# A change to a kernel

A Trainium2 kernel in raw Bass for eight cores. Each change is traced through the code before it is run; then its result is given, and at the end why.

## The inputs

From the reference program:

~~~python
kernel_name = 'mk_recurrent_d1_jaxref_2048_e7dc9e'
def setup_inputs(seed: int = 0):
    np.random.seed(seed)
    _w = jnp.asarray
    def _L0_attn_setup():
        import jax, jax.numpy as jnp
        import numpy as np
        import math
        DIM = 2048
        NUM_HEADS = 32
        HEAD_DIM = DIM // NUM_HEADS
        SEQ_LEN = 2048
        BATCH = 2
        ROPE_BASE = 10000.0
        def apply_rope(inputs, positions):
            head_dim = inputs.shape[-1]
            fraction = 2.0 * jnp.arange(head_dim // 2, dtype=inputs.dtype) / head_dim
            timescale = ROPE_BASE ** fraction
            sinusoid = positions[:, None] / timescale[None, None, :]
            sinusoid = sinusoid[..., None]
            sin = jnp.sin(sinusoid)
            cos = jnp.cos(sinusoid)
            first, second = jnp.split(inputs, 2, axis=-1)
            return jnp.concatenate([first * cos - second * sin, second * cos + first * sin], axis=-1)
        key = jax.random.key(seed)
        ks = jax.random.split(key, 9)
        s = 0.02
        inp = {'x': jax.random.normal(ks[0], (BATCH, SEQ_LEN, DIM), dtype=jnp.float32), 'wq_w': jax.random.normal(ks[1], (DIM, DIM), dtype=jnp.float32) * s, 'wq_b': jnp.zeros((DIM,), dtype=jnp.float32), 'wk_w': jax.random.normal(ks[2], (DIM, DIM), dtype=jnp.float32) * s, 'wk_b': jnp.zeros((DIM,), dtype=jnp.float32), 'wv_w': jax.random.normal(ks[3], (DIM, DIM), dtype=jnp.float32) * s, 'wv_b': jnp.zeros((DIM,), dtype=jnp.float32), 'wo_w': jax.random.normal(ks[4], (DIM, DIM), dtype=jnp.float32) * s, 'wo_b': jnp.zeros((DIM,), dtype=jnp.float32)}
        return inp
    _L0_attn_in = _L0_attn_setup()
    def _L0_ffn_setup():
        import jax, jax.numpy as jnp
        import numpy as np
        EPS = 1e-08
        def _quantize(w):
            gamma = jnp.mean(jnp.abs(w))
            return jnp.clip(jnp.round(w / (gamma + EPS)), -1.0, 1.0)
        def _bitlinear(x, w):
            return jnp.matmul(x, _quantize(w).T)
        key = jax.random.key(seed)
        k1, k2, k3, k4 = jax.random.split(key, 4)
        d, h = (2048, 5632)
        x = jax.random.normal(k1, (4, 2048, d), dtype=jnp.float32)
        w1 = jax.random.normal(k2, (h, d), dtype=jnp.float32)
        w2 = jax.random.normal(k3, (h, d), dtype=jnp.float32)
        w3 = jax.random.normal(k4, (d, h), dtype=jnp.float32)
        return {'x': x, 'w1': w1, 'w2': w2, 'w3': w3}
    _L0_ffn_in = _L0_ffn_setup()
    _d = {
        "L0_attn_x": _L0_attn_in["x"],
        "L0_attn_wq_w": _L0_attn_in["wq_w"],
        "L0_attn_wq_b": _L0_attn_in["wq_b"],
        "L0_attn_wk_w": _L0_attn_in["wk_w"],
        "L0_attn_wk_b": _L0_attn_in["wk_b"],
        "L0_attn_wv_w": _L0_attn_in["wv_w"],
        "L0_attn_wv_b": _L0_attn_in["wv_b"],
        "L0_attn_wo_w": _L0_attn_in["wo_w"],
        "L0_attn_wo_b": _L0_attn_in["wo_b"],
        "L0_ffn_w1": _L0_ffn_in["w1"],
        "L0_ffn_w2": _L0_ffn_in["w2"],
        "L0_ffn_w3": _L0_ffn_in["w3"],
    }
    _x0 = _d["L0_attn_x"]
    _d["L0_attn_x"] = jax.random.normal(jax.random.fold_in(jax.random.key(seed), 1), (8, 2048, 2048), dtype=_x0.dtype)
    del _x0
    return _d
~~~

## The kernel

This version passes the check below. Parts that the changes do not touch are left out, as marked.

~~~python
import contextlib
import numpy as np
import ml_dtypes
import concourse.bass as bass
import concourse.mybir as mybir
from concourse.bass_utils import run_bass_kernel_spmd
F32 = mybir.dt.float32
BF16 = mybir.dt.bfloat16
FP8 = mybir.dt.float8e4
AF = mybir.ActivationFunctionType
ALU = mybir.AluOpType
AX = mybir.AxisListType
L, D, H, NH = 2048, 2048, 5632, 32
LT, DT, HT, NP = L // 128, D // 128, H // 128, NH // 2
SPP = 20
NS = NP * SPP
NG = 2 * HT * 2
STEP = [(qb, kt0, kt0 == 0, kt0 + 2 == 4 * qb + 4) for qb in range(4) for kt0 in range(0, 4 * qb + 4, 2)]
BLOCK_END = {}
for _p in range(NP):
    for _i, _s in enumerate(STEP):
        if _s[3]:
            BLOCK_END[_p * SPP + _i] = 4 * _p + _s[0]
DIAG = [i for i in range(NS) if STEP[i % SPP][1] >= 4 * STEP[i % SPP][0]]
MASKS_TO = {s: n + 1 for n, s in enumerate(DIAG)}
RING, BANK, BEFORE = [], [], []
_last, _next = [-1, -1], 0
def _use(kind, p, a, bank):
    RING.append((kind, p, a))
    BANK.append(bank)
    BEFORE.append(-1)
    return len(RING) - 1
def _follow(r):
    BEFORE[r] = _last[BANK[r]]
    _last[BANK[r]] = r
def _item(kind, p, a, norm=None):
    global _next
    b, _next = _next, 1 - _next
    if norm is None:
        r = _use(kind, p, a, b)
        _follow(r)
        return [(r, 0, DT)]
    rn = _use(norm[0], norm[1], 0, 1 - b)
    r = _use(kind, p, a, b)
    _follow(r)
    _follow(rn)
    return [(r, 0, DT // 2), (rn, 0, 1), (r, DT // 2, DT)]
PRE = {}
for _lt in range(LT):
    PRE[_lt] = []
    if _lt >= 1 and _lt % 4 == 0:
        PRE[_lt] += _item("q", 0, _lt // 4 - 1) + _item("k", 0, _lt // 4 - 1)
    if 1 <= _lt <= 10:
        PRE[_lt] += _item("V", 0, _lt - 1)
PRE[LT - 1] += (_item("q", 0, 3) + _item("k", 0, 3) + _item("V", 0, 10, ("nq", 0)) + _item("V", 0, 11, ("nk", 0))
                + _item("V", 0, 12, ("b1", 0)) + _item("V", 0, 13, ("b2", 0)) + _item("V", 0, 14)
                + _item("V", 0, 15))
FILL = {s: [] for s in range(NS)}
ENDS = {s: [] for s in range(NS)}
for _p in range(NP - 1):
    _v = _p < 12
    _n, _g, _k = _p + 1, _p // 4 + 1, (_p % 4) * 4
    seq = [_item("q", _n, 0), _item("q", _n, 1), _item("q", _n, 2), _item("q", _n, 3), _item("k", _n, 0),
           _item("k", _n, 1, ("nq", _n)), _item("k", _n, 2), _item("k", _n, 3)]
    if _v:
        seq += [_item("V", _g, _k, ("nk", _n)), _item("V", _g, _k + 1, ("b1", _n)),
                _item("V", _g, _k + 2, ("b2", _n)), _item("V", _g, _k + 3)]
    _x = 0
    for _r, _a, _b in [piece for item in seq for piece in item]:
# ... lines 70 to 85 left out
def ends_of(pieces):
    return [r for r, a, b in pieces if b in (1, DT)]
NR = len(RING)
USE = {u: r for r, u in enumerate(RING)}
PIECE = {}
for _r, (_kind, _p, _a) in enumerate(RING):
    if _kind in "qk" and len(_kind) == 1:
        PIECE[_kind, _p, _a] = len(PIECE)
ROTS = {s: [] for s in range(NS + 4)}
for _s in range(NS):
    for _r in ENDS[_s]:
        if RING[_r][0] in ("q", "k"):
            ROTS[_s + 2].append(RING[_r])
GAM = {}
for _s in range(NS):
    if (_s // SPP) % 4 and _s % SPP not in (9, 13, 16, 17) and len(GAM) < NG:
        GAM[_s] = len(GAM)
assert len(GAM) == NG
EXTRA = {ht: [] for ht in range(HT)}
for _ht in range(21):
    EXTRA[_ht] = [("g3", j) for j in range(44 * _ht // 21, 44 * (_ht + 1) // 21)]
    EXTRA[_ht + 22] = [("w3", j) for j in range(44 * _ht // 21, 44 * (_ht + 1) // 21)]
STAGE = [("w1", 0), ("w2", 0)]
TILES_OF = {}
for _ht in range(HT):
    _n0 = len(STAGE)
    _e = EXTRA[_ht]
    if _ht + 1 < HT:
        STAGE += [("w1", _ht + 1)] + _e[:1] + [("w2", _ht + 1)] + _e[1:]
    TILES_OF[_ht] = list(range(_n0, len(STAGE)))
NQ_TO, NG3_TO = [], []
for _w, _j in STAGE:
    NQ_TO.append((NQ_TO[-1] if NQ_TO else 0) + (_w != "g3"))
    NG3_TO.append((NG3_TO[-1] if NG3_TO else 0) + (_w == "g3"))
STAGE_NO = {t: k for k, t in enumerate(STAGE)}
NSTAGE = len(STAGE)
def unit(it):
    return it + (it >= 88)
def build_nc():
    nc = bass.Bass("TRN2", target_bir_lowering=False, detect_race_conditions=False)
    def ext(name, sh, dt=F32):
        return nc.dram_tensor(name, sh, dt, kind="ExternalInput")
    def internal(name, sh, dt):
        return nc.dram_tensor(name, sh, dt, kind="Internal")
# ... lines 130 to 140 left out
    out_t = nc.dram_tensor("out", [L, D], F32, kind="ExternalOutput")
    ctx_d = internal("ctx_d", [NP * 128, L], BF16)
    sum_d = internal("sum_d", [2, 2048], F32)
# ... lines 144 to 147 left out
    def sem(name):
        return es.enter_context(nc.semaphore(name))
    def sems(name, n):
        return [sem(f"{name}{i}") for i in range(n)]
    def sb(name, sh, dt):
        return es.enter_context(nc.sbuf_tensor(name, sh, dt))
# ... lines 154 to 159 left out
    gacc = sb("gacc", [128, NG + HT], F32)
# ... lines 161 to 174 left out
    TOP = nc.sbuf_top
    BASE = TOP - 204800
    def at(name, sh, dt, off):
        return nc.alloc_sbuf_tensor_at(name, sh, dt, offset=BASE + off)
    nc.sbuf_top = BASE
    XNT = at("XNT", [128, DT * L], BF16, 0)
    VB = [at(f"VB{i}", [128, LT * 512], BF16, 65536 + i * 16384) for i in range(2)]
    WV = at("WV", [128, DT * 512], BF16, 98304)
    WQK = [at(f"WQK{i}", [128, 2 * DT * 128], BF16, 114688 + i * 8192) for i in range(2)]
    RAW = at("RAW", [128, 2 * L], BF16, 131072)
    SWP = at("SWP", [128, L], BF16, 139264)
    ROT0 = at("ROT0", [128, 2 * L], BF16, 143360)
    CTXO = [at(f"CTXO{i}", [128, 512], BF16, 151552 + i * 1024) for i in range(2)]
    ROT1 = at("ROT1", [128, 2 * L], BF16, 155648)
    ROT = [ROT0, ROT1]
    PB = [at(f"PB{i}", [128, 2048], BF16, 163840 + i * 4096) for i in range(2)]
    CTXS = [at(f"CTXS{i}", [128, 512], F32, o) for i, o in enumerate((172032, 174080, 153600))]
    SUMS = [at("SUMS0", [128, 512], F32, 176128), sums1]
    RB = at("RB", [128, 512], F32, 178176)
    GST = [at(f"GST{i}", [128, 1024], F32, 180224 + i * 4096) for i in range(2)]
    TAB = at("TAB", [128, 2 * L], BF16, 188416)
    SQ = [at(f"SQ{i}", [128, L], BF16, 196608 + i * 4096) for i in range(2)]
    XB = [at(f"XB{i}", [128, D], F32, o) for i, o in enumerate((81920, 90112, 155648, 163840, 180224))]
    XNB = [at(f"XNB{i}", [128, D], BF16, 172032 + i * 4096) for i in range(2)]
    LNJ = at("LNJ", [128, D], BF16, 151552)
    WO_PLACE = ([98304 + i * 4096 for i in range(4)] + [65536 + i * 4096 for i in range(4)]
                + [114688 + i * 4096 for i in range(4)] + [131072, 135168, 143360, 147456])
    WO = [at(f"WO{i}", [128, D], BF16, o) for i, o in enumerate(WO_PLACE)]
    BO = at("BO", [128, D], BF16, 139264)
    CTXL = [at(f"CTXL{i}", [128, NP * 256], BF16, o) for i, o in enumerate((188416, 81920, 90112))]
    SOUT = [at(f"SOUT{i}", [128, 1024], BF16, 196608 + i * 2048) for i in range(4)]
    W3R = at("W3R", [128, HT * D], FP8, 65536)
    WST = [at(f"WST{i}", [128, 2048], F32, 155648 + i * 8192) for i in range(3)]
    T8 = [at(f"T8_{i}", [128, 2 * DT * 128], FP8, 180224 + i * 4096) for i in range(2)]
    HIDS = [at(f"HIDS{i}", [128, 512], BF16, 188416 + i * 1024) for i in range(8)]
    SIG = [at(f"SIG{i}", [128, 512], BF16, 196608 + i * 1024) for i in range(4)]
    GJ = at("GJ", [128, 2048], BF16, 200704)
    HL = [at(f"HL{i}", [128, HT * 256], BF16, o) for i, o in enumerate((155648, 0, 22528))]
    XT = [at(f"XT{i}", [128, 1024], F32, 45056 + i * 4096) for i in range(4)]
    ST = [at(f"ST{i}", [128, 1024], BF16, 61440 + i * 2048) for i in range(2)]
    OT = [at(f"OT{i}", [128, 1024], F32, 180224 + i * 4096) for i in range(2)]
    GT = [at(f"GT{i}", [128, 1024], BF16, 196608 + i * 2048) for i in range(2)]
    def banks(group):
        with contextlib.ExitStack() as g:
            return [g.enter_context(nc.psum_tensor(n, sh, dt)) for n, sh, dt in group]
# ... lines 220 to 223 left out
    PSC, R = [psA, psB], [R0, R1]
    PP = banks([(f"PP{i}", [128, 1024], F32) for i in range(4)])
    POS = [PP[2], PP[0], PP[1]]
    l_cb, l_cf, l_bq, l_bv, l_bo, l_x = sem("l_cb"), sem("l_cf"), sem("l_bq"), sem("l_bv"), sem("l_bo"), sems("l_x", 5)
    l_wqk, l_wv, l_wo = sems("l_wqk", 2), sem("l_wv"), sem("l_wo")
    l_tab0, l_tab, l_swp, l_g = (sem("l_tab0"), sem("l_tab"), sems("l_swp", 4),
                                        sems("l_g", 2))
    l_ctx, l_st, l_hl, l_hlf = sems("l_ctx", 3), sems("l_st", 3), sems("l_hl", 3), sem("l_hlf")
    l_xt, l_s = sems("l_xt", 4), sems("l_s", 2)
    h_1, h_2, h_3, h_4 = sems("h_1", 2), sems("h_2", 2), sems("h_3", 2), sems("h_4", 2)
    s_ctx, s_s, s_hid, s_out = sems("s_ctx", 4), sems("s_s", 4), sems("s_hid", 8), sems("s_out", 2)
    p_tr, p_ring, p_s, p_pv, p_o, p_th = (sem("p_tr"), sem("p_ring"), sem("p_s"), sem("p_pv"), sem("p_o"),
                                          sem("p_th"))
    p_x1, p_up, p_dn = sem("p_x1"), sem("p_up"), sem("p_dn")
    a_st, a_sum, a_std, a_exp, a_sig, a_g3, a_g = (sem("a_st"), sem("a_sum"), sem("a_std"), sem("a_exp"),
                                                   sem("a_sig"), sem("a_g3"), sem("a_g"))
    v_init, v_nm, v_rs, v_xn, v_xnt = sem("v_init"), sem("v_nm"), sem("v_rs"), sem("v_xn"), sem("v_xnt")
    v_ring, v_sq, v_rm, v_rot, v_pr = sem("v_ring"), sem("v_sq"), sem("v_rm"), sem("v_rot"), sem("v_pr")
    v_mask, v_zero, v_cev, v_sev, v_ra, v_rcp, v_scl = (sem("v_mask"), sem("v_zero"), sem("v_cev"),
                                                        sem("v_sev"), sem("v_ra"), sem("v_rcp"), sem("v_scl"))
    v_gam, v_gs, v_th, v_oev, v_qg, v_q = (sem("v_gam"), sem("v_gs"), sem("v_th"), sem("v_oev"), sem("v_qg"),
                                           sem("v_q"))
    v_up, v_gm, v_out = sem("v_up"), sem("v_gm"), sem("v_out")
    o_rt = sem("o_rt")
    def rot_cols(m, lb):
        c = (m == "k") * L + lb * 512
        return slice(c, c + 512)
    def sync_program(e):
        def load_x(t):
            e.dma_start(out=XB[t % 5][:, :], in_=x_in.ap()[t * 128:(t + 1) * 128, :]).then_inc(l_x[t % 5], 16)
        def swaps(kind, p, lb):
            n = PIECE[kind, p, lb]
            e.wait_ge(v_ring, USE[kind, p, lb] + 1)
            if n >= 4:
                e.wait_ge(v_rot, n - 3)
            c = (n % 4) * 512
            for q in range(4):
                src = (q ^ 1) * 32
                e.dma_start(out=SWP[q * 32:q * 32 + 32, c:c + 512],
                            in_=RAW[src:src + 32, rot_cols(kind, lb)]).then_inc(l_swp[n % 4], 16)
        def load_tab(p):
            if p >= 1:
                e.wait_ge(v_rot, 8 * p)
            e.dma_start(out=TAB[:, :], in_=rope_in.ap()[p * 128:(p + 1) * 128, :]).then_inc(l_tab, 16)
        def block_steps(s):
            b = BLOCK_END.get(s - 3)
            if b is not None:
                e.wait_ge(v_sev, b + 1)
                e.dma_start(out=sum_d.ap()[b % 2:b % 2 + 1, :].rearrange("a (g c) -> (a g) c", g=4),
                            in_=bass.AP(SUMS[b % 2], 0, [[32 * 512, 4], [1, 512]])).then_inc(h_1[b % 2], 16)
            b = BLOCK_END.get(s - 4)
            if b is not None:
                e.wait_ge(h_1[b % 2], 16 * (b // 2 + 1))
                if b >= 2:
                    e.wait_ge(v_ra, b - 1)
                e.dma_start(out=bass.AP(rsm, (b % 2) * 16, [[32, 128], [4, 4], [1, 4]]),
                            in_=bass.AP(sum_d, (b % 2) * 2048, [[4, 128], [512, 4], [1, 4]])).then_inc(h_2[b % 2], 16)
            b = BLOCK_END.get(s - 7)
            if b is not None:
                e.wait_ge(v_rcp, b + 1)
                e.dma_start(out=bass.AP(rec_d, (b % 2) * 1024, [[4, 128], [512, 2], [1, 4]]),
                            in_=bass.AP(rec, (b % 2) * 8, [[16, 128], [4, 2], [1, 4]])).then_inc(h_3[b % 2], 16)
            b = BLOCK_END.get(s - 8)
            if b is not None:
                e.wait_ge(h_3[b % 2], 16 * (b // 2 + 1))
                if b >= 1:
                    e.wait_ge(v_scl, b)
                for h in range(2):
                    e.dma_start(out=RB[h * 64:h * 64 + 64, :],
                                in_=bass.AP(rec_d, (b % 2) * 1024 + h * 512, [[0, 64], [1, 512]])
                                ).then_inc(h_4[b % 2], 16)
            b = BLOCK_END.get(s - 11)
            if b is not None:
                e.wait_ge(v_scl, b + 1)
                p, qb = b // 4, b % 4
                e.dma_start(out=ctx_d.ap()[p * 128:(p + 1) * 128, qb * 512:(qb + 1) * 512],
                            in_=CTXO[b % 2][:, :]).then_inc(s_ctx[qb], 16)
        def load_ctx(c):
            e.wait_ge(s_ctx[c // 2], 16 * NP)
            if c == 0:
                e.wait_ge(v_rot, 8 * NP)
            elif c < 3:
                e.wait_ge(p_pv, NS)
            else:
                e.wait_ge(p_o, 4 * (c - 2))
            e.dma_start(out=bass.AP(CTXL[c % 3], 0, [[NP * 256, 128], [256, NP], [1, 256]]),
                        in_=bass.AP(ctx_d, c * 256, [[L, 128], [128 * L, NP], [1, 256]])).then_inc(l_ctx[c % 3], 16)
        def load_stage(k):
            if k >= 3:
                if STAGE[k - 3][0] == "g3":
                    e.wait_ge(a_g3, NG3_TO[k - 3])
                else:
                    e.wait_ge(v_q, NQ_TO[k - 3])
            what, j = STAGE[k]
            src = {"w1": w1_in, "w2": w2_in, "g3": w3_in, "w3": w3_in}[what]
            e.dma_start(out=WST[k % 3][:, :], in_=src.ap()[j * 128:(j + 1) * 128, :]).then_inc(l_st[k % 3], 16)
        for t in range(5):
            load_x(t)
        for lt in range(LT):
            if lt + 5 < LT:
                e.wait_ge(v_xn, lt + 1)
                load_x(lt + 5)
            if lt in (6, 10, 14):
# ... lines 327 to 331 left out
        for s in range(NS + 1):
# ... lines 333 to 336 left out
            if s % SPP == SPP - 1 and s // SPP + 2 < NP:
                load_tab(s // SPP + 2)
            if s == NS - 1:
                load_ctx(0)
        for k in range(32):
            if k >= 1:
                block_steps(NS + k)
            if k == 1:
                load_ctx(1)
                load_ctx(2)
            if k == 3:
                e.wait_ge(p_s, 2 * NS)
                load_stage(0)
                load_stage(1)
            if k == 9:
                e.wait_ge(v_scl, 4 * NP)
                load_stage(2)
            if k >= 4 and k % 4 == 0 and k // 4 + 2 < 8:
                load_ctx(k // 4 + 2)
        for k in range(3, NSTAGE):
            load_stage(k)
        def hid_stored(ht_end, lb):
            for b in (lb, lb + 4):
                last = max(i for i in range(lb, 4 * ht_end, 4) if i % 8 == b)
                e.wait_ge(s_hid[b], 16 * (last // 8 + 1))
        def load_hl(j, h0, h1, signal):
            e.dma_start(out=HL[j % 3][:, h0 * 256:h1 * 256],
                        in_=hid_d.ap()[j * 128:(j + 1) * 128, h0 * 256:h1 * 256]).then_inc(signal, 16)
# ... lines 365 to 389 left out
    def act_program(e):
# ... lines 391 to 393 left out
        def total(t):
            e.wait_ge(l_x[t % 5], 16 * (t // 5 + 1))
            if t >= 1:
                e.wait_ge(a_sum, t)
            if t >= 2:
                e.wait_ge(a_st, t - 1)
            e.activation(LNJ[:, :], XB[t % 5][:, :], AF.Copy, accum_out=st[:, 6 * t:6 * t + 1]).then_inc(a_sum, 1)
# ... lines 401 to 413 left out
        for s in range(NS):
            p = s // SPP
            qb, kt0, first, last = STEP[s % SPP]
            if s % SPP == 0:
                e.wait_ge(v_ring, USE["b2", p, 0] + 1)
            if s >= 2:
                e.wait_ge(p_pv, s - 1)
# ... lines 421 to 458 left out
    def pe_program(e):
        def ring_use(r, a, b):
            kind, p, n = RING[r]
            bank = R[BANK[r]]
            if a == 0:
                if BEFORE[r] >= 0:
                    e.wait_ge(v_ring, BEFORE[r] + 1)
                if kind == "q" and n == 0:
                    e.wait_ge(l_wqk[p % 2], 32 * (p // 2 + 1))
                if kind == "V" and n == 0:
                    e.wait_ge(l_wv, 32 * (p + 1))
            if kind in ("q", "k"):
# ... lines 471 to 475 left out
                if b == DT:
                    t.then_inc(p_ring, 1)
            elif kind == "V":
                for dt in range(a, b):
                    t = e.matmul(bank[:, :], XNT[:, dt * L + n * 128:dt * L + n * 128 + 128],
                                 WV[:, dt * 512:(dt + 1) * 512], start=(dt == 0), stop=(dt == DT - 1))
                if b == DT:
                    t.then_inc(p_ring, 1)
            elif kind in ("nq", "nk"):
                m = kind[1]
                e.wait_ge(v_sq, PIECE[m, p, 3] + 1)
                for lb in range(4):
                    t = e.matmul(bank[lb * 32:lb * 32 + 32, :], blk,
                                 SQ[m == "k"][:, lb * 512:(lb + 1) * 512], start=True, stop=True)
                t.then_inc(p_ring, 1)
            elif kind == "b1":
                e.wait_ge(l_cf, 16)
                e.wait_ge(v_ring, USE["nk", p, 0] + 1)
                for i in range(2):
                    t = e.matmul(bank[0:1, i * 128:(i + 1) * 128], nmx[:, i:i + 1], ident_f,
                                 start=True, stop=True)
                t.then_inc(p_ring, 1)
            else:
                e.wait_ge(o_rt, p + 1)
                e.matmul(bank[:, 0:2], ones_f[0:1, :], rt[:, :], start=True, stop=True).then_inc(p_ring, 1)
        def scores(s):
            p = s // SPP
            qb, kt0, first, last = STEP[s % SPP]
            rt_ = ROT[p % 2]
# ... lines 505 to 518 left out
        def context(s):
# ... lines 520 to 525 left out
            if first:
                if qb == 0:
                    e.wait_ge(v_zero, p + 1)
                    e.wait_ge(v_ring, USE["V", p // 4, 15] + 1)
                if s >= 1:
                    e.wait_ge(v_cev, 4 * p + qb)
# ... lines 532 to 551 left out
        for lt in range(LT):
            e.wait_ge(v_xn, lt + 1)
            for hf in range(2):
                if lt >= 2:
# ... lines 556 to 574 left out
        def out_item(n):
            lt, nh = n // 2, n % 2
            if n == 0:
                e.wait_ge(v_ring, NR)
                e.wait_ge(l_wo, 16 * 16)
            elif n < 3:
                e.wait_ge(a_exp, 2 * NS)
            else:
                e.wait_ge(v_oev, n - 2)
# ... lines 584 to 594 left out
        for n in range(1, 32):
            out_item(n)
            if n == 3:
                e.wait_ge(v_gs, 2)
                e.wait_ge(v_sev, 4 * NP)
                e.matmul(SM[:, 0:2], ones_f, gs[:, 0:2], start=True, stop=True).then_inc(p_th, 1)
        for it in range(4 * HT):
            ht, lb = it // 4, it % 4
            if it == 88:
                e.wait_ge(v_gs, 3)
                e.wait_ge(v_up, 88 - 3)
                e.matmul(PP[88 % 4][:, 0:1], ones_f, gs[:, 2:3], start=True, stop=True).then_inc(p_up, 1)
            u = unit(it)
            if it < 4:
# ... lines 609 to 612 left out
            for w in range(2):
                if lb == 0:
                    e.wait_ge(v_q, NQ_TO[STAGE_NO["w1" if w == 0 else "w2", ht]])
                for dt in range(DT):
                    c = w * 2048 + dt * 128
                    t = e.matmul(PP[u % 4][:, w * 512:(w + 1) * 512], T8[ht % 2][:, c:c + 128],
                                 XNT[:, dt * L + lb * 512:dt * L + lb * 512 + 512],
                                 start=(dt == 0), stop=(dt == DT - 1))
                t.then_inc(p_up if w else p_x1, 1)
        e.wait_ge(v_up, 4 * HT + 1)
        for n in range(32):
# ... lines 624 to 632 left out
            def product(h, q):
                o = h * D + nh * 1024 + q * 512
                return e.matmul(PP[n % 4][:, q * 512:(q + 1) * 512],
                                HL[j % 3][:, h * 256 + (lt % 2) * 128:h * 256 + (lt % 2) * 128 + 128],
                                W3R[:, o:o + 512], start=(h == 0), stop=(h == HT - 1))
# ... lines 638 to 647 left out
    def dve_program(e):
        e.memset(eps[:, :], 1e-5).then_inc(v_init, 1)
        e.memset(half[:, :], 0.5).then_inc(v_init, 1)
        def mean(t):
            c = 6 * t
            e.wait_ge(a_sum, t + 1)
            e.tensor_scalar(st[:, c + 1:c + 2], st[:, c:c + 1], -1.0 / D, None, ALU.mult).then_inc(v_nm, 1)
        def normalise(t):
            c = 6 * t
            e.wait_ge(a_std, t + 1)
            e.reciprocal(st[:, c + 4:c + 5], st[:, c + 3:c + 4]).then_inc(v_rs, 1)
            e.wait_ge(v_rs, 2 * t + 1)
            e.tensor_tensor(st[:, c + 5:c + 6], st[:, c + 1:c + 2], st[:, c + 4:c + 5], ALU.mult).then_inc(v_rs, 1)
            e.wait_ge(v_rs, 2 * t + 2)
            if t >= 2:
                e.wait_ge(p_tr, 2 * (t - 1))
            e.tensor_scalar(XNB[t % 2][:, :], XB[t % 5][:, :], st[:, c + 4:c + 5], st[:, c + 5:c + 6],
                            ALU.mult, ALU.add).then_inc(v_xn, 1)
        def turned(t):
            for hf in range(2):
                e.wait_ge(p_tr, 2 * t + hf + 1)
                dst = bass.AP(XNT, hf * 8 * L + t * 128, [[DT * L, 128], [L, 8], [1, 128]])
                src = bass.AP(pT[2 * (t % 2) + hf], 0, [[1024, 128], [128, 8], [1, 128]])
                e.tensor_copy(dst, src).then_inc(v_xnt, 1)
        def ring_out(r):
            kind, p, n = RING[r]
            bank = R[BANK[r]]
            e.wait_ge(p_ring, r + 1)
            if kind in ("q", "k"):
                b = (kind == "k") * NP + p
                if p == 0:
                    e.wait_ge(l_bq, 16)
                if p >= 1:
                    e.wait_ge(v_rot, PIECE[kind, p - 1, n] + 1)
                e.tensor_scalar(RAW[:, rot_cols(kind, n)], bank[:, :], bqk[:, b:b + 1], None, ALU.add
                                ).then_inc(v_ring, 1)
                e.wait_ge(v_ring, r + 1)
                e.tensor_tensor(SQ[kind == "k"][:, n * 512:(n + 1) * 512], RAW[:, rot_cols(kind, n)],
                                RAW[:, rot_cols(kind, n)], ALU.mult).then_inc(v_sq, 1)
            elif kind == "V":
                if n == 0:
                    e.wait_ge(l_bv, 16 * (p + 1))
                    if p == 1:
                        e.wait_ge(v_xn, LT)
                    if p >= 2:
                        e.wait_ge(p_pv, 4 * SPP * (p - 1))
                e.tensor_tensor(VB[p % 2][:, n * 512:(n + 1) * 512], bank[:, :], bv[p % 2][:, :],
                                ALU.add).then_inc(v_ring, 1)
            elif kind in ("nq", "nk"):
                i = int(kind == "nk")
                e.tensor_reduce(nmx[:, i:i + 1], bank[:, :], AX.X, ALU.max).then_inc(v_ring, 1)
            elif kind == "b1":
                e.tensor_reduce(mx[:, :], bass.AP(bank, 0, [[512, 1], [128, 2], [16, 2], [32, 4]]),
                                AX.X, ALU.max).then_inc(v_ring, 1)
                e.wait_ge(v_ring, r + 1)
                e.tensor_tensor(pr[:, :], mx[:, 0:2], mx[:, 2:4], ALU.mult).then_inc(v_pr, 1)
            else:
                if p >= 2:
                    e.wait_ge(a_exp, 2 * SPP * (p - 1))
                g = 2 * (p % 2)
                e.tensor_scalar(negm[:, g:g + 2], bank[:, 0:2], -0.125, None, ALU.mult).then_inc(v_ring, 1)
        def rotate(kind, p, lb):
            n = PIECE[kind, p, lb]
            c = (n % 4) * 512
            cols = rot_cols(kind, lb)
            if lb == 0 and p >= 2:
                e.wait_ge(p_s, 2 * SPP * (p - 1))
            if p == 0:
                e.wait_ge(l_tab0, 16)
            else:
                e.wait_ge(l_tab, 16 * p)
            e.wait_ge(l_swp[n % 4], 64 * (n // 4 + 1))
            e.tensor_tensor(ROT[p % 2][:, cols], RAW[:, cols], TAB[:, lb * 512:(lb + 1) * 512], ALU.mult
                            ).then_inc(v_rm, 1)
            e.tensor_tensor(SWP[:, c:c + 512], SWP[:, c:c + 512], TAB[:, L + lb * 512:L + (lb + 1) * 512],
                            ALU.mult).then_inc(v_rm, 1)
            e.wait_ge(v_rm, 2 * n + 2)
            e.tensor_tensor(ROT[p % 2][:, cols], ROT[p % 2][:, cols], SWP[:, c:c + 512], ALU.add
                            ).then_inc(v_rot, 1)
        def block_steps(s):
            b = BLOCK_END.get(s - 10)
            if b is not None:
                e.wait_ge(h_4[b % 2], 32 * (b // 2 + 1))
                if b >= 2:
                    q = b - 2
                    e.wait_ge(s_ctx[q % 4], 16 * (q // 4 + 1))
                e.tensor_tensor(CTXO[b % 2][:, :], CTXS[b % 3][:, :], RB[:, :], ALU.mult).then_inc(v_scl, 1)
            b = BLOCK_END.get(s - 2)
            if b is not None:
                e.wait_ge(p_pv, s - 1)
                if b >= 3:
                    e.wait_ge(v_scl, b - 2)
                e.tensor_copy(CTXS[b % 3][:, :], CX[:, :]).then_inc(v_cev, 1)
                if b >= 2:
                    e.wait_ge(h_1[b % 2], 16 * (b // 2))
                e.tensor_copy(SUMS[b % 2][:, :], SM[:, :]).then_inc(v_sev, 1)
            b = BLOCK_END.get(s - 6)
            if b is not None:
                e.wait_ge(h_2[b % 2], 16 * (b // 2 + 1))
                if b >= 2:
                    e.wait_ge(h_3[b % 2], 16 * (b // 2))
                o = (b % 2) * 8
                e.tensor_tensor(bass.AP(rec, o, [[16, 128], [4, 2], [1, 4]]),
                                bass.AP(rsm, 2 * o, [[32, 128], [8, 2], [1, 4]]),
                                bass.AP(rsm, 2 * o + 4, [[32, 128], [8, 2], [1, 4]]), ALU.add).then_inc(v_ra, 1)
                e.wait_ge(v_ra, b + 1)
                e.reciprocal(rec[:, o:o + 8], rec[:, o:o + 8]).then_inc(v_rcp, 1)
        def mask(s):
            qb, kt0, first, last = STEP[s % SPP]
            d0 = (kt0 - 4 * qb) * 128
            e.wait_ge(a_exp, 2 * s + 2)
            if qb == 0 and first:
                z = bass.AP(PB[s % 2], 512, [[2048, 128], [1024, 2], [1, 128]])
                e.memset(z, 0.0).then_inc(v_zero, 1)
            if s == 0:
                e.wait_ge(l_cb, 16)
            m = bass.AP(PB[s % 2], d0, [[2048, 128], [1024, 2], [640, 2], [1, 128]])
            tri = bass.AP(cb, tri_o, [[320, 128], [0, 2], [0, 2], [1, 128]])
            e.tensor_tensor(m, m, tri, ALU.mult).then_inc(v_mask, 1)
        def quantise(k):
            what, j = STAGE[k]
            n = NQ_TO[k]
            mi = {"w1": 0, "w2": 1, "w3": 2}[what]
            if what == "w3":
                dst = W3R[:, j * D:(j + 1) * D]
            else:
                dst = T8[j % 2][:, mi * 2048:(mi + 1) * 2048]
                if j >= 2:
                    e.wait_ge(p_up, unit(4 * (j - 2) + 3) + 1)
            e.wait_ge(l_st[k % 3], 16 * (k // 3 + 1))
            e.tensor_scalar(dst, WST[k % 3][:, :], th[:, mi:mi + 1], None, ALU.is_ge, saturate=False
                            ).then_inc(v_qg, 1)
            e.wait_ge(v_qg, n)
            e.scalar_tensor_tensor(dst, WST[k % 3][:, :], nth[:, mi:mi + 1], dst, ALU.is_le, ALU.subtract,
                                   saturate=False).then_inc(v_q, 1)
        def threshold(src, mi, w):
            e.tensor_scalar(th[:, mi:mi + w], src, 0.5 / (H * D), 0.5e-8, ALU.mult, ALU.add).then_inc(v_th, 1)
            e.wait_ge(v_th, 1 + 2 * (mi // 2))
            e.tensor_scalar(nth[:, mi:mi + w], th[:, mi:mi + w], -1.0, None, ALU.mult).then_inc(v_th, 1)
        mean(0)
        for t in range(LT):
            if t + 1 < LT:
                mean(t + 1)
            normalise(t)
            if t >= 1:
                turned(t - 1)
                for r in ends_of(PRE[t - 1]):
                    ring_out(r)
            if t in (7, 11, 15):
                rotate("q", 0, (t - 7) // 4)
                rotate("k", 0, (t - 7) // 4)
        turned(LT - 1)
        late = ends_of(PRE[LT - 1])
        for r in late[:4]:
            ring_out(r)
        rotate("q", 0, 3)
        ring_out(late[4])
        rotate("k", 0, 3)
        for r in late[5:]:
            ring_out(r)
        for s in range(NS):
# ... lines 809 to 811 left out
            if s in MASKS_TO:
                mask(s)
            for piece in ROTS[s]:
                rotate(*piece)
            if s in GAM:
                c = GAM[s]
                e.wait_ge(l_g[c % 2], 16 * (c // 2 + 1))
                e.tensor_reduce(gacc[:, c:c + 1], GST[c % 2][:, :], AX.X, ALU.add, apply_absolute_value=True
                                ).then_inc(v_gam, 1)
        e.wait_ge(l_bo, 16)
        for n in range(32):
            nh = n % 2
            block_steps(NS + n)
            e.wait_ge(p_o, n + 1)
            if n >= 4:
                e.wait_ge(s_s[n % 4], 16 * (n // 4))
            e.tensor_tensor(SOUT[n % 4][:, :], POS[n % 3][:, :], BO[:, nh * 1024:(nh + 1) * 1024], ALU.add
                            ).then_inc(v_oev, 1)
            if n == 2:
                e.wait_ge(v_gam, NG)
                for i in range(2):
                    e.tensor_reduce(gs[:, i:i + 1], gacc[:, i * 2 * HT:(i + 1) * 2 * HT], AX.X, ALU.add
                                    ).then_inc(v_gs, 1)
            if n == 5:
                e.wait_ge(p_th, 1)
                threshold(SM[:, 0:2], 0, 2)
                e.wait_ge(v_th, 2)
            if n in (10, 12):
                quantise((n - 10) // 2)
        for ht in range(HT):
            tiles = [k for k in TILES_OF[ht] if STAGE[k][0] != "g3"]
            for lb in range(4):
                it = 4 * ht + lb
                if it == 88:
                    e.wait_ge(p_up, 89)
# ... lines 847 to 849 left out
                u = unit(it)
                for k in tiles[lb:lb + 1] if lb < 3 else tiles[3:]:
                    if ht == 22 and lb == 0:
                        e.wait_ge(p_o, 32)
                    quantise(k)
# ... lines 855 to 860 left out
            if ht == 21:
                e.wait_ge(a_g3, HT)
                e.tensor_reduce(gs[:, 2:3], gacc[:, NG:NG + HT], AX.X, ALU.add).then_inc(v_gs, 1)
        for n in range(33):
            w = 1024 if n < 31 else 512
# ... lines 866 to 877 left out
    def pool_program(e):
        def load_wqk(p):
            for m in range(2):
                w = m * DT * 128
                e.dma_start(out=WQK[p % 2][:, w:w + DT * 128],
                            in_=wqk_in.ap()[p * 128:(p + 1) * 128, w:w + DT * 128]).then_inc(l_wqk[p % 2], 16)
        def load_wv(g):
            e.dma_start(out=bv[g % 2][:, :], in_=bass.AP(bv_in, g * 512, [[0, 128], [1, 512]])).then_inc(l_bv, 16)
            for hf in range(2):
                e.dma_start(out=WV[:, hf * 4096:(hf + 1) * 4096],
                            in_=wv_in.ap()[g * 128:(g + 1) * 128, hf * 4096:(hf + 1) * 4096]).then_inc(l_wv, 16)
        def load_wo(p):
            e.dma_start(out=WO[p][:, :], in_=wo_in.ap()[p * 128:(p + 1) * 128, :]).then_inc(l_wo, 16)
        def root(p):
            e.wait_ge(v_pr, p + 1)
            if p == 0:
                e.wait_ge(v_init, 2)
            else:
                e.wait_ge(p_ring, USE["b2", p - 1, 0] + 1)
            e.tensor_tensor(rt[:, :], pr[:, :], half[:, :], ALU.pow).then_inc(o_rt, 1)
        def load_g(c):
            if c >= 2:
                e.wait_ge(v_gam, c - 1)
            src = (w1_in, w2_in)[c // (2 * HT)]
            r = (c % (2 * HT)) // 2
            e.dma_start(out=GST[c % 2][:, :],
                        in_=src.ap()[r * 128:(r + 1) * 128, (c % 2) * 1024:(c % 2) * 1024 + 1024]
                        ).then_inc(l_g[c % 2], 16)
        load_wv(0)
        load_wqk(0)
        e.dma_start(out=TAB[:, :], in_=rope_in.ap()[0:128, :]).then_inc(l_tab0, 16)
        e.wait_ge(v_xn, 8)
        load_wqk(1)
        root(0)
        for s in range(NS):
            p = s // SPP
            if s % SPP == 0:
                if p + 2 < NP:
                    e.wait_ge(p_ring, USE["k", p, 3] + 1)
                    load_wqk(p + 2)
                if p % 4 == 0 and p // 4 + 1 < 4:
                    e.wait_ge(p_ring, USE["V", p // 4, 15] + 1)
                    load_wv(p // 4 + 1)
                if p == 12:
                    e.wait_ge(p_ring, USE["V", 3, 15] + 1)
                    for i in range(4):
                        load_wo(i)
                    e.wait_ge(p_pv, 12 * SPP)
                    for i in range(4, 8):
                        load_wo(i)
                if p == 15:
                    e.wait_ge(p_ring, NR)
                    for i in range(8, 12):
                        load_wo(i)
                    e.wait_ge(v_rot, 8 * NP)
                    e.wait_ge(p_s, 2 * 15 * SPP)
                    for i in range(12, 16):
                        load_wo(i)
                    e.dma_start(out=BO[:, :], in_=bass.AP(bo_in, 0, [[0, 128], [1, D]])).then_inc(l_bo, 16)
            if s == SPP - 4:
                e.wait_ge(p_tr, 2 * LT)
                load_g(0)
                load_g(1)
            for r in ENDS[s]:
                if RING[r][0] == "b1":
                    root(RING[r][1])
            if s in GAM and GAM[s] + 2 < NG:
                load_g(GAM[s] + 2)
        for it in range(4 * HT):
            ht, lb = it // 4, it % 4
            e.wait_ge(v_up, unit(it) + 1)
            e.dma_start(out=bass.AP(hid_d, 2 * lb * 128 * HT * 256 + ht * 256,
                                    [[HT * 256, 128], [128 * HT * 256, 2], [1, 256]]),
                        in_=bass.AP(HIDS[it % 8], 0, [[512, 128], [256, 2], [1, 256]])).then_inc(s_hid[it % 8], 16)
# ... lines 952 to 991 left out
    def f(a):
        return np.asarray(a, np.float32)
    def c(a, *sh):
        return np.ascontiguousarray(a).reshape(*sh)
# ... lines 996 to 1011 left out
def kernel(L0_attn_x, L0_attn_wq_w, L0_attn_wq_b, L0_attn_wk_w, L0_attn_wk_b,
           L0_attn_wv_w, L0_attn_wv_b, L0_attn_wo_w, L0_attn_wo_b,
           L0_ffn_w1, L0_ffn_w2, L0_ffn_w3):
    nc = build_nc()
    in_maps = make_in_maps(L0_attn_x, L0_attn_wq_w, L0_attn_wq_b, L0_attn_wk_w, L0_attn_wk_b,
                           L0_attn_wv_w, L0_attn_wv_b, L0_attn_wo_w, L0_attn_wo_b,
                           L0_ffn_w1, L0_ffn_w2, L0_ffn_w3, 8)
    res = run_bass_kernel_spmd(nc, in_maps, core_ids=list(range(8)))
    return np.stack([np.asarray(res.results[b]["out"], np.float32) for b in range(8)])
~~~

## The check

Each version is built for the chip and then run in the instruction-level simulator with its race detector on. The run must end, and the outputs must be finite and agree with the reference within bounds. A version can fail by a data race, a semaphore race, a deadlock, NaN or inf, wrong values, a read of memory that it has not written, or a refusal by the build. The simulator fills memory that was never written with NaN and refuses most reads of bytes that still belong to an earlier tile.

## Change 1, to the kernel above

~~~diff
--- before.py
+++ after.py
@@ -50,8 +50,8 @@
     PRE[_lt] = []
     if _lt >= 1 and _lt % 4 == 0:
         PRE[_lt] += _item("q", 0, _lt // 4 - 1) + _item("k", 0, _lt // 4 - 1)
-    if 1 <= _lt <= 10:
-        PRE[_lt] += _item("V", 0, _lt - 1)
+    if 5 <= _lt <= 14:
+        PRE[_lt] += _item("V", 0, _lt - 5)
 PRE[LT - 1] += (_item("q", 0, 3) + _item("k", 0, 3) + _item("V", 0, 10, ("nq", 0)) + _item("V", 0, 11, ("nk", 0))
                 + _item("V", 0, 12, ("b1", 0)) + _item("V", 0, 13, ("b2", 0)) + _item("V", 0, 14)
                 + _item("V", 0, 15))
@@ -97,9 +97,10 @@
         if RING[_r][0] in ("q", "k"):
             ROTS[_s + 2].append(RING[_r])
 GAM = {}
-for _s in range(NS):
-    if (_s // SPP) % 4 and _s % SPP not in (9, 13, 16, 17) and len(GAM) < NG:
-        GAM[_s] = len(GAM)
+for _p in range(NP):
+    _n = {0: 4, 4: 7, 8: 7, 12: 8, 15: 8}.get(_p, 13 if _p != 1 else 12)
+    for _k in range(_n):
+        GAM[_p * SPP + (_k * 20 + 10) // _n if _p else 16 + _k] = len(GAM)
 assert len(GAM) == NG
 EXTRA = {ht: [] for ht in range(HT)}
 for _ht in range(21):
@@ -191,7 +192,7 @@
     CTXS = [at(f"CTXS{i}", [128, 512], F32, o) for i, o in enumerate((172032, 174080, 153600))]
     SUMS = [at("SUMS0", [128, 512], F32, 176128), sums1]
     RB = at("RB", [128, 512], F32, 178176)
-    GST = [at(f"GST{i}", [128, 1024], F32, 180224 + i * 4096) for i in range(2)]
+    GST = [at(f"GST{i}", [128, 1024], F32, o) for i, o in enumerate((180224, 184320, 200704))]
     TAB = at("TAB", [128, 2 * L], BF16, 188416)
     SQ = [at(f"SQ{i}", [128, L], BF16, 196608 + i * 4096) for i in range(2)]
     XB = [at(f"XB{i}", [128, D], F32, o) for i, o in enumerate((81920, 90112, 155648, 163840, 180224))]
@@ -227,7 +228,7 @@
     l_cb, l_cf, l_bq, l_bv, l_bo, l_x = sem("l_cb"), sem("l_cf"), sem("l_bq"), sem("l_bv"), sem("l_bo"), sems("l_x", 5)
     l_wqk, l_wv, l_wo = sems("l_wqk", 2), sem("l_wv"), sem("l_wo")
     l_tab0, l_tab, l_swp, l_g = (sem("l_tab0"), sem("l_tab"), sems("l_swp", 4),
-                                        sems("l_g", 2))
+                                        sems("l_g", 3))
     l_ctx, l_st, l_hl, l_hlf = sems("l_ctx", 3), sems("l_st", 3), sems("l_hl", 3), sem("l_hlf")
     l_xt, l_s = sems("l_xt", 4), sems("l_s", 2)
     h_1, h_2, h_3, h_4 = sems("h_1", 2), sems("h_2", 2), sems("h_3", 2), sems("h_4", 2)
@@ -278,12 +279,12 @@
                     e.wait_ge(v_ra, b - 1)
                 e.dma_start(out=bass.AP(rsm, (b % 2) * 16, [[32, 128], [4, 4], [1, 4]]),
                             in_=bass.AP(sum_d, (b % 2) * 2048, [[4, 128], [512, 4], [1, 4]])).then_inc(h_2[b % 2], 16)
-            b = BLOCK_END.get(s - 7)
+            b = BLOCK_END.get(s - 9)
             if b is not None:
                 e.wait_ge(v_rcp, b + 1)
                 e.dma_start(out=bass.AP(rec_d, (b % 2) * 1024, [[4, 128], [512, 2], [1, 4]]),
                             in_=bass.AP(rec, (b % 2) * 8, [[16, 128], [4, 2], [1, 4]])).then_inc(h_3[b % 2], 16)
-            b = BLOCK_END.get(s - 8)
+            b = BLOCK_END.get(s - 10)
             if b is not None:
                 e.wait_ge(h_3[b % 2], 16 * (b // 2 + 1))
                 if b >= 1:
@@ -292,7 +293,7 @@
                     e.dma_start(out=RB[h * 64:h * 64 + 64, :],
                                 in_=bass.AP(rec_d, (b % 2) * 1024 + h * 512, [[0, 64], [1, 512]])
                                 ).then_inc(h_4[b % 2], 16)
-            b = BLOCK_END.get(s - 11)
+            b = BLOCK_END.get(s - 14)
             if b is not None:
                 e.wait_ge(v_scl, b + 1)
                 p, qb = b // 4, b % 4
@@ -348,7 +349,7 @@
                 e.wait_ge(p_s, 2 * NS)
                 load_stage(0)
                 load_stage(1)
-            if k == 9:
+            if k == 17:
                 e.wait_ge(v_scl, 4 * NP)
                 load_stage(2)
             if k >= 4 and k % 4 == 0 and k // 4 + 2 < 8:
@@ -484,9 +485,10 @@
             elif kind in ("nq", "nk"):
                 m = kind[1]
                 e.wait_ge(v_sq, PIECE[m, p, 3] + 1)
+                sq = SQ[m == "k" and p == 0]
                 for lb in range(4):
                     t = e.matmul(bank[lb * 32:lb * 32 + 32, :], blk,
-                                 SQ[m == "k"][:, lb * 512:(lb + 1) * 512], start=True, stop=True)
+                                 sq[:, lb * 512:(lb + 1) * 512], start=True, stop=True)
                 t.then_inc(p_ring, 1)
             elif kind == "b1":
                 e.wait_ge(l_cf, 16)
@@ -669,6 +671,11 @@
                 dst = bass.AP(XNT, hf * 8 * L + t * 128, [[DT * L, 128], [L, 8], [1, 128]])
                 src = bass.AP(pT[2 * (t % 2) + hf], 0, [[1024, 128], [128, 8], [1, 128]])
                 e.tensor_copy(dst, src).then_inc(v_xnt, 1)
+        def square(kind, p, n):
+            e.wait_ge(v_ring, USE[kind, p, n] + 1)
+            sq = SQ[kind == "k" and p == 0]
+            e.tensor_tensor(sq[:, n * 512:(n + 1) * 512], RAW[:, rot_cols(kind, n)],
+                            RAW[:, rot_cols(kind, n)], ALU.mult).then_inc(v_sq, 1)
         def ring_out(r):
             kind, p, n = RING[r]
             bank = R[BANK[r]]
@@ -681,9 +688,8 @@
                     e.wait_ge(v_rot, PIECE[kind, p - 1, n] + 1)
                 e.tensor_scalar(RAW[:, rot_cols(kind, n)], bank[:, :], bqk[:, b:b + 1], None, ALU.add
                                 ).then_inc(v_ring, 1)
-                e.wait_ge(v_ring, r + 1)
-                e.tensor_tensor(SQ[kind == "k"][:, n * 512:(n + 1) * 512], RAW[:, rot_cols(kind, n)],
-                                RAW[:, rot_cols(kind, n)], ALU.mult).then_inc(v_sq, 1)
+                if p == 0 or (kind, n) != ("k", 0):
+                    square(kind, p, n)
             elif kind == "V":
                 if n == 0:
                     e.wait_ge(l_bv, 16 * (p + 1))
@@ -696,6 +702,8 @@
             elif kind in ("nq", "nk"):
                 i = int(kind == "nk")
                 e.tensor_reduce(nmx[:, i:i + 1], bank[:, :], AX.X, ALU.max).then_inc(v_ring, 1)
+                if kind == "nq" and p >= 1:
+                    square("k", p, 0)
             elif kind == "b1":
                 e.tensor_reduce(mx[:, :], bass.AP(bank, 0, [[512, 1], [128, 2], [16, 2], [32, 4]]),
                                 AX.X, ALU.max).then_inc(v_ring, 1)
@@ -725,7 +733,7 @@
             e.tensor_tensor(ROT[p % 2][:, cols], ROT[p % 2][:, cols], SWP[:, c:c + 512], ALU.add
                             ).then_inc(v_rot, 1)
         def block_steps(s):
-            b = BLOCK_END.get(s - 10)
+            b = BLOCK_END.get(s - 13)
             if b is not None:
                 e.wait_ge(h_4[b % 2], 32 * (b // 2 + 1))
                 if b >= 2:
@@ -741,7 +749,7 @@
                 if b >= 2:
                     e.wait_ge(h_1[b % 2], 16 * (b // 2))
                 e.tensor_copy(SUMS[b % 2][:, :], SM[:, :]).then_inc(v_sev, 1)
-            b = BLOCK_END.get(s - 6)
+            b = BLOCK_END.get(s - 8)
             if b is not None:
                 e.wait_ge(h_2[b % 2], 16 * (b // 2 + 1))
                 if b >= 2:
@@ -793,9 +801,9 @@
                 turned(t - 1)
                 for r in ends_of(PRE[t - 1]):
                     ring_out(r)
-            if t in (7, 11, 15):
-                rotate("q", 0, (t - 7) // 4)
-                rotate("k", 0, (t - 7) // 4)
+            if t in (11, 13, 15):
+                rotate("q", 0, (t - 11) // 2)
+                rotate("k", 0, (t - 11) // 2)
         turned(LT - 1)
         late = ends_of(PRE[LT - 1])
         for r in late[:4]:
@@ -815,8 +823,8 @@
                 rotate(*piece)
             if s in GAM:
                 c = GAM[s]
-                e.wait_ge(l_g[c % 2], 16 * (c // 2 + 1))
-                e.tensor_reduce(gacc[:, c:c + 1], GST[c % 2][:, :], AX.X, ALU.add, apply_absolute_value=True
+                e.wait_ge(l_g[c % 3], 16 * (c // 3 + 1))
+                e.tensor_reduce(gacc[:, c:c + 1], GST[c % 3][:, :], AX.X, ALU.add, apply_absolute_value=True
                                 ).then_inc(v_gam, 1)
         e.wait_ge(l_bo, 16)
         for n in range(32):
@@ -836,8 +844,8 @@
                 e.wait_ge(p_th, 1)
                 threshold(SM[:, 0:2], 0, 2)
                 e.wait_ge(v_th, 2)
-            if n in (10, 12):
-                quantise((n - 10) // 2)
+            if n in (16, 18):
+                quantise((n - 16) // 2)
         for ht in range(HT):
             tiles = [k for k in TILES_OF[ht] if STAGE[k][0] != "g3"]
             for lb in range(4):
@@ -896,17 +904,19 @@
                 e.wait_ge(p_ring, USE["b2", p - 1, 0] + 1)
             e.tensor_tensor(rt[:, :], pr[:, :], half[:, :], ALU.pow).then_inc(o_rt, 1)
         def load_g(c):
-            if c >= 2:
-                e.wait_ge(v_gam, c - 1)
+            if c >= 3:
+                e.wait_ge(v_gam, c - 2)
             src = (w1_in, w2_in)[c // (2 * HT)]
             r = (c % (2 * HT)) // 2
-            e.dma_start(out=GST[c % 2][:, :],
+            e.dma_start(out=GST[c % 3][:, :],
                         in_=src.ap()[r * 128:(r + 1) * 128, (c % 2) * 1024:(c % 2) * 1024 + 1024]
-                        ).then_inc(l_g[c % 2], 16)
+                        ).then_inc(l_g[c % 3], 16)
+        load_wqk(0)
+        e.wait_ge(v_xn, 1)
         load_wv(0)
-        load_wqk(0)
+        e.wait_ge(v_xn, 6)
         e.dma_start(out=TAB[:, :], in_=rope_in.ap()[0:128, :]).then_inc(l_tab0, 16)
-        e.wait_ge(v_xn, 8)
+        e.wait_ge(v_xn, 12)
         load_wqk(1)
         root(0)
         for s in range(NS):
@@ -934,15 +944,16 @@
                     for i in range(12, 16):
                         load_wo(i)
                     e.dma_start(out=BO[:, :], in_=bass.AP(bo_in, 0, [[0, 128], [1, D]])).then_inc(l_bo, 16)
-            if s == SPP - 4:
+            if s == 2:
                 e.wait_ge(p_tr, 2 * LT)
-                load_g(0)
-                load_g(1)
+                e.wait_ge(p_ring, USE["nk", 0, 0] + 1)
+                for c in range(3):
+                    load_g(c)
             for r in ENDS[s]:
                 if RING[r][0] == "b1":
                     root(RING[r][1])
-            if s in GAM and GAM[s] + 2 < NG:
-                load_g(GAM[s] + 2)
+            if s in GAM and GAM[s] + 3 < NG:
+                load_g(GAM[s] + 3)
         for it in range(4 * HT):
             ht, lb = it // 4, it % 4
             e.wait_ge(v_up, unit(it) + 1)
~~~

### Trace

1. Hunks in order.
 - PRE: V items 0 to 9 move from lt 1..10 to lt 5..14.
 - GAM: a new table of steps for the 176 gamma reductions.
 - GST: a third buffer at 200704; `l_g` becomes three semaphores, modulus 3.
 - Sync `block_steps`: `rec_d` store s-7 to s-9, RB load s-8 to s-10, context store s-11 to s-14. `load_stage(2)` k 9 to 17.
 - PE norms and DVE `square`: for p >= 1 both q and k use SQ[0]; the square of k0 is delayed past `nq`.
 - DVE `block_steps`: scale s-10 to s-13, reciprocal part s-6 to s-8.
 - Rotations of pair 0 at t 11, 13, 15; `quantise` at n 16, 18.
 - Pool: `load_g` three deep, start loads paced by `v_xn`, first gamma loads at s == 2.

2. PRE. PRE[4] holds q0, k0; PRE[5..7] one V each; PRE[8] and PRE[12] hold q, k, V. Item count is unchanged, so bank parity at PRE[15] is the same. In PRE[12] the third item waits `v_ring` of the first, which DVE drains at t=13 after `turned(12)`. Old PRE[8] had this shape too, and normalise(13) asks only `p_tr` 24. The PE loop body is left out, so its place for transposes is not visible. V n now runs five tiles after its column was normalised. Nothing cyclic is printed.

3. GAM count. Ten pairs of 13 give 130; plus 4, 12, 7, 7, 8, 8 gives 176 = NG. Within a pair (20k+10)//13 gives 0,2,3,...,19, distinct; p=0 uses 16..19. The assertion holds.

4. Does GST[2] collide? It covers 200704..204800, which is SQ[1]. SQ[1] is now used only for k of pair 0. Pool at s == 2 runs `e.wait_ge(p_ring, USE["nk", 0, 0] + 1)`, after PE's last read of it. Later owners are SOUT[2], SOUT[3] and GJ. The last GST[2] tile is c=173, read at s=313. DVE then passes its own `v_ra` wait at s=319 (block 62 ends 311, +8), before writing SOUT[2] at n=2. GJ itself appears only in its allocation line, so its use is not visible. Loading c waits `v_gam` c-2, meaning c-3 is reduced. Closed.

5. Can Pool starve DVE? `load_g(c)` issues at the step of c-3, needing only c-3 reduced. At s=300 Pool waits for rotations and scores of earlier steps, while three tiles are already issued. No cycle.

6. Shared SQ[0]. For p >= 1 the ring order is q0..q3, k0, nq, k1, k2, k3. `nq` waits `v_sq` for q3; ring_out(nq) waits `p_ring`, then `square("k", p, 0)` overwrites SQ[0]. The `v_sq` order still equals PIECE order. q of the next pair follows ring_out(nk) where the order is printed. Closed there.

7. Pair 0 rotations. Swap n=4 waits `v_rot` 1, given at t=11; n=5 waits 2; their rotations come at t=15. The sync lines for lt 6, 10, 14 are left out, but the helper's waits are met.

8. Block steps need the ends: 1, 5, 11, 19, then 21, 25, 31, 39. Successive gaps are 4, 6, 8, 2; two-block gaps are 10, 14, 10, 6; three-block gaps are at least 12.
 - CTXS: evict b at end+2 needs scale b-3 at end+13: gap 11 is needed, 12 exists. Closed.
 - RB: sync at 31 (b=4) waits scale of b=3, at DVE step 32, whose `h_4` comes from sync 29. The swap lines are left out; from the printed ones no cycle shows.
 - `rec_d`: storing b+2 at end+9 comes after the RB load of b+1, which waited `v_scl` b+1, so the read of b is over. With gap 2 this is 11 against 10. Closed.

9. `sum_d` remains: row b%2 is written at sync end(b)+3 and read by the `rsm` load at end(b)+4. What ensures block b-2's read has ended before block b's write? The read signals `h_2`; its only printed waiter is the DVE reciprocal part, now at end(b-2)+8. The write waits `v_sev` b+1, signalled by the DVE evict at end(b)+2.

10. Take b=5, row 1, with block 3 before it. Sync step 23 issues the read of row 1. DVE step 27 serves both `BLOCK_END.get(s - 2)` (25, block 5) and `BLOCK_END.get(s - 8)` (19, block 3). In program order the evict comes first: it increments `v_sev` to 6, and only afterwards comes `e.wait_ge(h_2[b % 2], ...)`. Under the old s-6 that wait stood at step 25, two steps ahead of the evict.

11. Does another wait close it? The evict waits `v_scl` 3 (block 2) and `h_1[1]` 32 (block 3's store, not its read). Sync step 28 runs its s-3 part first: wait `v_sev` 6, then write row 1. The `v_rcp` wait for block 3 also falls in step 28, but in the s-9 part, after that write. The `v_ra` wait comes at step 29. No printed chain leads from `h_2` of block 3 to the write.

12. Does the shared sync queue order them? The Trainium skill's DMA page says nothing orders DMAs across the 16 engines, and within one queue of one engine descriptors start in order. The store's outer dimension is 4 and the load's is 128, so they split over engines differently. The read is unordered with the write. The same occurs for 7 and 9, 11 and 13, and so on.

13. Tail. Block 63 ends 319: scale at n=12, context store at k=13, before `load_ctx(6)` at k=16. `load_stage(2)` at 17 has `v_scl` 64, and quantise at 16 follows the `v_gam` wait. No stall shows.

14. Weighing: the `sum_d` read of block 3 against the write of block 5 lacks an ordering edge on every schedule, although the real interval is several steps, so values would likely survive. No earlier fault was found. The forecast is a data race on DRAM; the remaining doubt is whether the detector treats two DMAs of one queue as ordered.

Verdict before the run: it fails with a data race (chance of passing: 24 in 100).

### Result

The version failed with a data race.

~~~text
RaceCondition: Single-core race (core 0)
WRITE(sum_d) without proper synchronization with prior op READ(sum_d) that updates h_21 to 480, but this WRITE only waited on h_21 >= 464. Both are SDMA packets (numbered per (queue, engine) ring, over the whole run, in the order their producers registered them): prior is packets on HWDGE queue of SP (qSPDynamicHW) engines 0,1,2,3,4,5,6,7,8,9,10,11,12,13,14,15 (#897 on engine 0); current is packets on HWDGE queue of SP (qSPDynamicHW) engines 0,1,2,3 (#901 on engine 0): the two DMAs spray these bytes over their engines differently (or the simulator does not know which engine moves which byte of [cut]
Prior Instruction I-1722 :  SP DMACopy out=[dt.float32@rsm_set+16:[[32, 128], [4, 4], [1, 4]]] in=[dt.float32@sum_d_set+2048:[[4, 128], [512, 4], [1, 4]]] queue=qSPDynamicHW mode=Copy oob_is_err=True cce_op=AluOpType.bypass single_packet=False ant_dge_precooked=True  update:S[h_21]+=16
Current Instruction I-1731 :  SP DMACopy out=[dt.float32@sum_d_set+2048:[[512, 4], [1, 512]]] in=[dt.float32@SUMS1_set:[[16384, 4], [1, 512]]] queue=qSPDynamicHW mode=Copy oob_is_err=True cce_op=AluOpType.bypass single_packet=False ant_dge_precooked=False  update:S[h_11]+=16
~~~

## Trying a fix

Steps 9 to 12 found it. `h_21` is `h_2[1]`: 480 is block 59's read of row 1, 464 block 57's. The current write is block 61's; steps 299 and 305 repeat the gap of six. The store must wait for `h_2` of block b-2.

~~~diff
--- before.py
+++ after.py
@@ -271,4 +271,6 @@
             if b is not None:
                 e.wait_ge(v_sev, b + 1)
+                if b >= 2:
+                    e.wait_ge(h_2[b % 2], 16 * (b // 2))
                 e.dma_start(out=sum_d.ap()[b % 2:b % 2 + 1, :].rearrange("a (g c) -> (a g) c", g=4),
                             in_=bass.AP(SUMS[b % 2], 0, [[32 * 512, 4], [1, 512]])).then_inc(h_1[b % 2], 16)
~~~

For block 61 the new wait asks 480, exactly the completion of block 59's read. That read is issued at sync step 303 and the store at 308, so no cycle arises; the smallest two-block gap is six. `rsm`, `rec`, `rec_d` and `RB` keep their own waits through the last pair and the tail. The remaining doubt is a later hazard in left-out lines, where the moved tail steps meet the output phase. Chance of passing: 87 in 100.

The patched version passed the check.

The run confirms that with the added `h_2` wait the detector reports nothing and the run ends with good values; it was not run on a chip. The patch cures the fault: the row's earlier read has completed before the store starts. It gives up only the overlap of that read with the store, and no part of the change. The printed code shows no other place to mend.

## Why change 1 failed

The rule comes from the Trainium skill's DMA page: nothing orders DMAs across the 16 engines, so one queue does not order a write behind an earlier read that is split over its engines differently.

In the passing kernel, `s - 6` put DVE's `h_2` wait two steps ahead of the evict, so `v_sev` carried it to sync's store.

On a chip the read uses 16 engines and the write 0 to 3, and nothing orders the write's packets behind read packets on another engine; the row could be overwritten early, though five steps of slack make that rare (not run).

The trace in hindsight. The forecast of a data race was right, by the right cause, and the patched version's pass bears it out. Steps 9 to 12 decided it.

The message names a later pair of blocks than the trace's 3 and 5. Step 14's "lacks an ordering edge on every schedule", said of 3 and 5, and step 12's "The same occurs for 7 and 9, 11 and 13" rest on the sync loop's left-out lines: the swaps there likely order these pairs, since the report falls in pair 15, which has no next pair to rotate. If so, both statements were too wide.

The result settles step 14's doubt: the detector does not take one queue as order when the two DMAs spray the bytes over their engines differently. It confirms step 12's different split over engines.

To carry over. When a consumer's wait is moved to a later pipeline step, find each buffer reuse that relied on it through another semaphore, and compare the new step with that semaphore's increment at the smallest block gap, including order inside one step.
